# A change to a kernel

A Trainium2 kernel in raw Bass. Each change is traced through the code before it is run; then its result is given, and at the end why.

## The inputs

The reference program's inputs, by name, type and shape:

~~~text
x: float32 [50000, 160]
src: int32 [50000]
dst: int32 [50000]
edge_attr_10: float32 [50000, 10]
edge_attr_4: float32 [50000, 4]
edge_attr_8: float32 [50000, 8]
node_vec1: float32 [50000, 1]
L0_gnn_W1_s: float32 [64, 64]
L0_gnn_W1_v: float32 [32, 32]
L0_gnn_fc_w1: float32 [8, 64]
L0_gnn_fc_b1: float32 [64]
L0_gnn_fc_w2: float32 [64, 192]
L0_gnn_fc_b2: float32 [192]
L0_gnn_W2_s: float32 [96, 96]
L0_gnn_W2_v: float32 [96, 32]
L0_gnn_Wsc_s: float32 [64, 96]
L0_gnn_Wsc_v: float32 [32, 32]
L1_gnn_W_si0: float32 [64, 64]
L1_gnn_W_si1: float32 [32, 32]
L1_gnn_W_l1_0: float32 [64, 64]
L1_gnn_W_l1_1: float32 [32, 32]
L1_gnn_W_l2_00: float32 [64, 64]
L1_gnn_W_l2_10: float32 [32, 64]
L1_gnn_W_l2_01: float32 [64, 32]
L1_gnn_W_l2_11: float32 [32, 32]
L1_gnn_W_fc1: float32 [10, 100]
L1_gnn_W_fc2: float32 [100, 192]
~~~

## The kernel

This version passes the check below. Parts that the changes do not touch are left out, as marked.

~~~python
from contextlib import ExitStack
import numpy as np
import concourse.bass as bass
from concourse import mybir
F32 = mybir.dt.float32
I32 = mybir.dt.int32
BF16 = mybir.dt.bfloat16
ALU = mybir.AluOpType
ACT = mybir.ActivationFunctionType
AX = mybir.AxisListType
N = 50000
E = 50000
P = 128
MUL0, MUL1 = 64, 32
VEC = 3 * MUL1
D = MUL0 + VEC
SW = MUL0 + MUL1
BLOCKS = 4 * SW // P
WN = 2 * MUL0 + 2 * MUL1
W_SV, W_VV, W_SS, W_VS = 0, MUL0, SW, SW + MUL0
NT = 100
TILES = N // NT
PAIR = 2
NB = TILES // PAIR
RING = 8
ROW = 392
EP = P * ROW
CHUNKS = EP // P
REC = 6
LISTED = 512
TC = LISTED // P
EPS = 1e-5
PARTS = 3
HALF = P // PAIR
PARTS_X = 3
XW = PARTS_X * HALF
HE = PARTS_X * P
HN = PARTS_X * NT
AHEAD, BEHIND = 3, 9
# ... lines 40 to 45 stand in the diff
    def freed(self, depth):
        return self.n if self.serial else self.n - depth + 1
    def freed_m(self, depth):
        return self.m if self.serial else self.m - depth + 1
def main_turn(b):
    if not 0 <= b < NB:
        return None
    return Turn(b, b, b // RING, b % RING, b % 2, PAIR, False)
def run_steps(step, begin=0):
    for s in range(begin, NB + BEHIND + 1):
        step(lambda k: main_turn(s - k))
def out_cols(outw):
    def col(feature):
        return 0 if feature < SW else outw + (feature // SW - 1) * MUL1
    return [(col(k * P), col((k + 1) * P - 1) + MUL1) for k in range(BLOCKS)]
def hold(eng, sem, count):
    if isinstance(count, int) and count <= 0:
        return
    eng.wait_ge(sem, count)
def wait_apart(eng, sem, count, passed):
    if isinstance(count, int) and count <= 0:
        return
    eng.wait_ge(sem, count)
    eng.sem_inc(passed, 1)
def build(nc, x, node_a, node_col, edge_rec, dst_rows, dst_next, row_last, ee, wts, out):
    xmid = nc.dram_tensor("xmid", [N, D], F32, kind="Internal").ap()
    sources = nc.dram_tensor("sources", [2, N, D], F32, kind="Internal").ap()
    long_tab = nc.dram_tensor("long_tab", [LISTED, 4], I32, kind="Internal").ap()
    nf = ee[0].shape[0]
    ee_parts = nc.dram_tensor("ee_parts", [PARTS * nf, EP], BF16, kind="Internal").ap()
    long_num = nc.dram_tensor("long_num", [1, 1], I32, kind="Internal").ap()
    with ExitStack() as ctx:
        def sb(name, shape, dt=F32):
            return ctx.enter_context(nc.sbuf_tensor(name, shape, dt))
        def ps(name, shape, dt=F32):
            return ctx.enter_context(nc.psum_tensor(name, shape, dt))
        def sem(name):
            return ctx.enter_context(nc.semaphore(name))
# ... lines 84 to 87 left out
        w = {name: sb("w_" + name, list(ap.shape)) for name, ap in wts.items()}
        fc1_parts = sb("fc1_parts", [PARTS * PARTS * nf + PARTS, wts["fc1_0"].shape[1]], BF16)
        one_rows = sb("one_rows", [P, P], BF16)
        b2_parts = sb("b2_parts", [P, WN], BF16)
        S1 = RING + 1
        win = sb("win", [P, S1, PAIR, REC], I32)
        starts = sb("starts", [TC, P], I32)
        tile_i = sb("tile_i", [P, TC], I32)
        bound = sb("bound", [P, 2 * TC])
        full = sb("full", [P, 2 * TC])
        low = sb("low", [P, 2 * TC])
        steps = sb("steps", [P, CHUNKS])
# ... lines 100 to 102 left out
        s_list = sem("s_list")
# ... lines 104 to 107 left out
        ee_sb = sb("ee_sb", [SW, S1, PAIR, 2 * P], BF16)
        xg = sb("xg", [P, S1, PAIR, XW])
        xn = sb("xn", [P, S1, PAIR, XW])
        xo = sb("xo", [P, S1, PAIR, XW])
# ... lines 112 to 123 left out
        ev = sb("ev", [P, S1, PAIR, 2, D])
        he = sb("he", [P, 2, PARTS_X, PAIR, HALF])
        hn = sb("hn", [P, 2, PARTS_X, PAIR, HALF])
        she = sb("she", [P, S1, PAIR, 4])
        hT = sb("hT", [P, S1, HE + HN])
        hid = sb("hid", [P, 2, PAIR, P])
        xw_sb = sb("xw_sb", [P, 2, PAIR, D + WN])
        pw = sb("pw", [P, PAIR, MUL0])
        qv = sb("qv", [P, PAIR, 3, MUL1])
        tv = sb("tv", [P, 2, PAIR, MUL1])
        msg = sb("msg", [P, 2, PAIR, 4, SW])
        base = sb("base", [P, 1])
        base_i = sb("base_i", [P, 1], I32)
        dst_f = sb("dst_f", [P, 1])
        sel = sb("sel", [P, 2, PAIR, NT])
        aggT = sb("aggT", [P, 2, PAIR, BLOCKS, NT])
        fe = sb("fe", [P, 2, PAIR, 2 * SW])
        a_sb = sb("a_sb", [NT, TILES])
        long_a = sb("long_a", [NT, 1])
        hT_ps = ps("hT_ps", [P, PAIR, 512])
        xw_ps = ps("xw_ps", [P, PAIR, 512])
        agg_ps = ps("agg_ps", [P, PAIR, 512])
# ... lines 146 to 151 stand in the diff
    w, wts = v["w"], v["wts"]
    ident, iota_n, neghalf, zeros = v["ident"], v["iota_n"], v["neghalf"], v["zeros"]
    xn, xg, ee_sb, b2_parts, one_rows = v["xn"], v["xg"], v["ee_sb"], v["b2_parts"], v["one_rows"]
    dst_rows, dst_next, row_last = v["dst_rows"], v["dst_next"], v["row_last"]
    ee, ee_parts, fc1_parts = v["ee"], v["ee_parts"], v["fc1_parts"]
    long_tab, starts, agg_ps = v["long_tab"], v["starts"], v["agg_ps"]
    nf = ee[0].shape[0]
    e_buf = v["ev"][:, :, :, :, :].rearrange("p s j k c -> p (s j k c)")[:, 0:nf * ROW].rearrange("p (f r) -> p f r", r=ROW)
    e_parts = (v["hT"][:, :, :].rearrange("p s c -> p (s c)")[:, 0:PARTS * nf * ROW // 2].bitcast(BF16)
               .rearrange("p (g r) -> p g r", r=ROW))
    tile_i, bound, full, low, steps, ones, upper = (v[k] for k in ("tile_i", "bound", "full", "low", "steps", "ones", "upper"))
    iv = sb("iv", [P, 4 * P], I32)
    step_i = sb("step_i", [P, CHUNKS], I32)
    last_i = sb("last_i", [P, P], I32)
    d_i = sb("d_i", [P, 2, ROW], I32)
    scr = sb("scr", [P, 2, ROW])
    full_i = sb("full_i", [P, 2 * TC], I32)
    found_i = sb("found_i", [P, 2 * TC, ROW], I32)
# ... lines 170 to 176 stand in the diff
    s_order = sem("s_order")
    s_ee = sem("s_ee")
    s_cast = sem("s_cast")
    s_rest = sem("s_rest")
    s_parts = sem("s_parts")
    s_wparts = sem("s_wparts")
    s_stack = sem("s_stack")
    s_iota = sem("s_iota")
    s_ones = sem("s_ones")
    s_w = sem("s_w")
    s_vec = v["s_vec"]
    s_full = sem("s_full")
    s_found = [sem(f"s_found{k}") for k in range(2)]
    s_to_pe, s_from_pe = v["s_to_pe"], v["s_from_pe"]
    s_list = v["s_list"]
    nw = len(w)
    count = v["links"]
    eh = [slice(0, nf // 2), slice(nf // 2, nf)]
    with nc.Block() as block:
        @block.sync
        def _(sp):
            sp.dma_start(last_i[:, :], row_last.partition_broadcast(P)).then_inc(s_last, 16)
            sp.dma_start(e_buf[:, :, :], ee[0].rearrange("f (p r) -> p f r", p=P)).then_inc(s_ee, 16)
            sp.dma_start(d_i[:, 0, :], dst_rows).then_inc(s_order, 16)
            sp.dma_start(d_i[:, 1, :], dst_next).then_inc(s_order, 16)
            for name in w:
# ... lines 203 to 209 stand in the diff
            sp.wait_ge(s_list, 16)
            sp.wait_ge(s_parts, 16 * PARTS)
            sp.wait_ge(s_stack, 16 * (PARTS * PARTS + PARTS + PARTS * PAIR))
        @block.scalar
        def _(act):
            act.wait_ge(s_ones, 1)
            act.copy(ee_sb[:, :, :, :].rearrange("p s j (h e) -> p (s j h) e", h=2),
                     one_rows[0:SW, :].unsqueeze(1).to_broadcast([SW, 2 * PAIR * (RING + 1), P]))
            act.wait_ge(s_ee, 16)
            for g in range(PARTS):
                for k in range(2):
                    hold(act, s_rest, 2 * (g - 1) + k + 1)
                    act.copy(e_parts[:, g * nf + k * nf // 2:g * nf + (k + 1) * nf // 2, :], e_buf[:, eh[k], :]).then_inc(s_cast, 1)
            act.wait_ge(s_wparts, 1)
            for g in range(PARTS):
                for i in range(PARTS):
                    at = (g * PARTS + i) * nf
                    act.dma_start(fc1_parts[at:at + nf, :], w_parts[0:nf, g, :]).then_inc(s_stack, 16)
                at = PARTS * PARTS * nf + g
                act.dma_start(fc1_parts[at:at + 1, :], w_parts[nf:nf + 1, g, :]).then_inc(s_stack, 16)
                for j in range(PAIR):
                    act.dma_start(b2_parts[j * HALF + g:j * HALF + g + 1, :], b_parts[:, g, :]).then_inc(s_stack, 16)
        @block.gpsimd
        def _(pool):
            pool.iota(tile_i[:, :], pattern=[[P, TC]], base=0, channel_multiplier=1).then_inc(s_iota, 1)
            pool.memset(one_rows[:, :], 1.0).then_inc(s_ones, 1)
            pool.iota(iv[:, 0:P], pattern=[[1, P]], base=0, channel_multiplier=-1).then_inc(s_iota, 1)
            pool.iota(iv[:, P:P + PAIR * NT], pattern=[[1, PAIR * NT]], base=0, channel_multiplier=0).then_inc(s_iota, 1)
# ... lines 238 to 246 stand in the diff
            pool.wait_ge(s_full, 1)
            for k in range(2 * TC):
                pool.indirect_dma_start(out=found_i[:, k, :], out_offset=None, in_=dst_rows,
                                        in_offset=bass.IndirectOffsetOnAxis(ap=full_i[:, k:k + 1], axis=0)).then_inc(s_found[k // TC], 16)
        @block.vector
        def _(dve):
            def link(ins):
                count[0] += 1
                ins.then_inc(s_vec, 1)
                dve.wait_ge(s_vec, count[0])
            def remainder(g):
                for k in range(2):
                    dve.wait_ge(s_cast, 2 * g + k + 1)
                    dve.tensor_tensor(e_buf[:, eh[k], :], e_buf[:, eh[k], :], e_parts[:, g * nf + k * nf // 2:g * nf + (k + 1) * nf // 2, :],
                                      ALU.subtract).then_inc(s_rest, 1)
            dve.wait_ge(s_iota, 1)
            dve.tensor_scalar(bound[:, 0:TC], tile_i[:, :], float(NT), None, ALU.mult)
            link(dve.tensor_scalar(bound[:, TC:2 * TC], tile_i[:, :], float(NT), float(NT), ALU.mult, ALU.add))
            dve.wait_ge(s_last, 16)
            for k in range(2 * TC):
# ... lines 267 to 270 left out
            dve.wait_ge(s_iota, 4)
# ... lines 272 to 307 left out
            for k in range(2 * TC):
                dve.wait_ge(s_found[k // TC], 16 * TC)
                link(dve.tensor_scalar(scr[:, k % 2, :], found_i[:, k, :], bound[:, k:k + 1], 0.0, ALU.is_lt, ALU.add,
                                       accum_out=part[:, k:k + 1]))
            link(dve.scalar_tensor_tensor(out=low[:, :], in0=full[:, :], scalar=float(ROW), in1=part[:, :],
# ... lines 313 to 315 left out
            dve.tensor_scalar(low[:, :], low[:, :], ok[:, 0:1], None, ALU.mult).then_inc(s_to_pe, 1)
            dve.wait_ge(s_from_pe, 2)
            dve.tensor_copy(starts[:, :], agg_ps[0:TC, 1, 0:P])
        @block.tensor
        def _(pe):
            pe.wait_ge(s_to_pe, 1)
            pe.matmul(agg_ps[:, 0, 0:1], ones[:, :], bad[:, :], start=True, stop=True).then_inc(s_from_pe, 1)
            pe.wait_ge(s_to_pe, 2)
            pe.transpose(agg_ps[0:TC, 1, 0:P], low[:, 0:TC], ident[:, :]).then_inc(s_from_pe, 1)
class LongTiles:
    def __init__(self, nc, sb, sem, v):
        self.agg_ps, self.long_tab, self.long_num = v["agg_ps"], v["long_tab"], v["long_num"]
        self.tile_i, self.bound, self.low, self.steps, self.ones, self.upper, self.ok = (
            v[k] for k in ("tile_i", "bound", "low", "steps", "ones", "upper", "ok"))
        self.scr = sb("scr_long", [P, CHUNKS])
        self.num = sb("num", [P, TC])
        self.chunks = sb("chunks", [P, TC])
        self.flag = sb("flag", [P, TC])
        self.pos = sb("pos", [P, TC])
        self.run = sb("run", [P, TC + 1])
        self.rec = sb("rec", [P, TC, 4])
        self.rec_i = sb("rec_i", [P, TC, 4], I32)
        self.pos_i = sb("pos_i", [P, TC], I32)
        self.tot_i = sb("tot_i", [P, 1], I32)
        self.s_list = v["s_list"]
# ... lines 341 to 346 stand in the diff
            count[0] += 1
            ins.then_inc(self.s_vec, 1)
            dve.wait_ge(self.s_vec, count[0])
        low, num, chunks, flag, pos, run, rec, bound, ok = self.low, self.num, self.chunks, self.flag, self.pos, self.run, self.rec, self.bound, self.ok
        link(dve.tensor_tensor(num[:, :], low[:, TC:2 * TC], low[:, 0:TC], ALU.subtract))
        for k in range(TC):
            link(dve.tensor_scalar(self.scr[:, :], self.steps[:, :], num[:, k:k + 1], 0.0, ALU.is_lt, ALU.add,
                                   accum_out=chunks[:, k:k + 1]))
        link(dve.tensor_scalar(chunks[:, :], chunks[:, :], -float(CHUNKS), ok[:, 0:1], ALU.add, ALU.mult))
        link(dve.tensor_scalar(chunks[:, :], chunks[:, :], float(CHUNKS), None, ALU.add))
        link(dve.tensor_scalar(flag[:, :], chunks[:, :], 1.5, None, ALU.is_gt))
        link(dve.tensor_scalar(pos[:, :], bound[:, 0:TC], float(N) - 0.5, None, ALU.is_lt))
        dve.tensor_tensor(flag[:, :], flag[:, :], pos[:, :], ALU.mult).then_inc(self.s_to_pe, 1)
        dve.wait_ge(self.s_from_pe, 3)
        link(dve.memset(run[:, 0:1], 0.0))
        for k in range(TC):
            link(dve.tensor_tensor(run[:, k + 1:k + 2], run[:, k:k + 1], self.agg_ps[:, 1, P + k:P + k + 1], ALU.add))
        link(dve.tensor_tensor(pos[:, :], run[:, 0:TC], self.agg_ps[:, 1, 0:TC], ALU.add))
        link(dve.tensor_scalar(pos[:, :], pos[:, :], -2.0 * LISTED, None, ALU.add))
        link(dve.tensor_tensor(pos[:, :], pos[:, :], flag[:, :], ALU.mult))
        link(dve.tensor_scalar(pos[:, :], pos[:, :], 2.0 * LISTED, None, ALU.add))
        dve.tensor_copy(self.pos_i[:, :], pos[:, :])
        link(dve.tensor_scalar(run[:, TC:TC + 1], run[:, TC:TC + 1], 1.0, None, ALU.max))
        dve.tensor_copy(self.tot_i[:, :], run[:, TC:TC + 1])
        dve.tensor_copy(rec[:, :, 0], self.tile_i[:, :])
        dve.tensor_copy(rec[:, :, 1], low[:, 0:TC])
        dve.tensor_copy(rec[:, :, 2], chunks[:, :])
        link(dve.tensor_copy(rec[:, :, 3], bound[:, 0:TC]))
        dve.tensor_copy(self.rec_i[:, :, :], rec[:, :, :]).then_inc(self.s_rec, 1)
    def tensor(self, pe):
        pe.wait_ge(self.s_to_pe, 3)
        pe.matmul(self.agg_ps[:, 1, 0:TC], self.upper[:, :], self.flag[:, :], start=True, stop=True)
        pe.matmul(self.agg_ps[:, 1, P:P + TC], self.ones[:, :], self.flag[:, :], start=True, stop=True).then_inc(self.s_from_pe, 1)
    def sync(self, sp):
        sp.wait_ge(self.s_rec, 1)
        sp.dma_start(self.long_num, self.tot_i[0:1, :]).then_inc(self.s_list, 16)
    def gpsimd(self, pool, k):
        if k == 0:
            pool.wait_ge(self.s_rec, 1)
# ... lines 386 to 394 stand in the diff
    ident, iota_n, neghalf, zeros = v["ident"], v["iota_n"], v["neghalf"], v["zeros"]
    win, starts, ee_sb, xg, xn, xo = v["win"], v["starts"], v["ee_sb"], v["xg"], v["xn"], v["xo"]
    st, mv, ve, rs, nmr, he, hn, she = v["st"], v["mv"], v["ve"], v["rs"], v["nmr"], v["he"], v["hn"], v["she"]
    hT, hid, xw_sb, pw, qv, tv, msg = v["hT"], v["hid"], v["xw_sb"], v["pw"], v["qv"], v["tv"], v["msg"]
    base, base_i, sel, aggT, fe = v["base"], v["base_i"], v["sel"], v["aggT"], v["fe"]
    st2, mv2, ve2, rs2, nmr2, h2, hT2, ev = (v[k] for k in ("st2", "mv2", "ve2", "rs2", "nmr2", "h2", "hT2", "ev"))
    hT_ps, xw_ps, agg_ps, out_ps = v["hT_ps"], v["xw_ps"], v["agg_ps"], v["out_ps"]
    sources, a_sb, long_a, node_col = v["sources"], v["a_sb"], v["long_a"], v["node_col"]
    xw = D + WN
    pre_ps = hT_ps[:, :, 0:2 * D].rearrange("p j (k c) -> p j k c", k=2)
    near_ps, far_ps, hT2_ps = hT_ps[:, 0, 0:HE + NT], hT_ps[:, 1, 0:2 * NT], hT_ps[:, 1, 2 * NT:2 * NT + HN]
    if first:
        hid_ps = out_ps[:, 0, 2 * SW:2 * SW + P]
        w_ps = xw_ps[:, :, 0:xw]
    else:
        hid_ps = xw_ps[:, 1, 0:PAIR * P].rearrange("p (j e) -> p j e", j=PAIR)
        w_ps = xw_ps[:, 0, 0:PAIR * WN].rearrange("p (j c) -> p j c", j=PAIR)
    sums_ps = [agg_ps, agg_ps if first else hT_ps]
    rows_ps = [out_ps] if first else [out_ps[:, h, 0:PAIR * D].rearrange("p (j c) -> p j c", j=PAIR) for h in range(2)]
    deep = 1 if first else 2
    edge_rec, long_tab, long_num, ee = v["edge_rec"], v["long_tab"], v["long_num"], v["ee_parts"] if layer == 0 else v["ee"][1]
    nrow = ee.shape[0]
    krad = PARTS * nrow + PARTS if first else SW
    ee_all = ee_sb[:, :, :, 0:P] if first else ee_sb[:, :, :, :].bitcast(F32)
    fc1 = v["fc1_parts"] if first else w["fc1_"]
    hidden = 64 if first else 100
    one_rows, b2_parts = v["one_rows"], v["b2_parts"]
    S1 = RING + 1
    long_tiles = v["long_tiles"]
    outw = SW if first else MUL0
    def sem(name):
# ... lines 426 to 432 stand in the diff
    raw_stats = sem_first("raw_stats")
    mv_ready = sem_first("mv_ready")
    ve_ready = sem_first("ve_ready")
    rs_ready = sem_first("rs_ready")
    he_ready = sem_first("he_ready")
    nmr_ready = sem_first("nmr_ready")
    raw_stats2 = sem_first("raw_stats2")
    mv2_ready = sem_first("mv2_ready")
    ve2_ready = sem_first("ve2_ready")
    rs2_ready = sem_first("rs2_ready")
    nmr2_ready = sem_first("nmr2_ready")
    h2_ready = sem_first("h2_ready")
    hT2_done = sem_first("hT2_done")
    hT2_copied = sem_first("hT2_copied")
    pre_done = sem_first("pre_done")
    ev_ready = sem_first("ev_ready")
    she_ready = sem_first("she_ready")
    hn_ready = sem_first("hn_ready")
    xo_ready = sem_first("xo_ready")
    hT_done = sem_first("hT_done")
# ... lines 453 to 465 left out
    sel_ready = sem("sel_ready")
    agg_done = sem("agg_done")
    agg_closed = sem("agg_closed")
    aggT_copied = sem("aggT_copied")
    out_done = sem("out_done")
    gates_ready = sem_first("gates_ready")
    gated_ready = sem_first("gated_ready")
    rows_ready = sem("rows_ready")
    base_added = None if first else sem("base_added")
    base_in = sem("base_in")
    passed = sem("passed")
    per_store = 48 if first else 16
    def node_attr(t, j):
        return long_a[:, 0:1] if t.serial else a_sb[:, t.n * PAIR + j:t.n * PAIR + j + 1]
    def harmonics(t):
        return she[:, t.slot, 0:t.tiles, :] if first else win[:, t.slot, 0:t.tiles, 2:REC].bitcast(F32)
    def rows_of(dram, t):
        return dram[bass.ds(t.n * (PAIR * NT), PAIR * NT), :].rearrange("(j p) c -> p j c", p=NT)
    def in_parts(row):
        return row.rearrange("p (c m) -> p c m", c=PARTS_X)
    def wait_hT(eng, done, t, behind):
        eng.wait_ge(done, t.n + 1 if t.serial else min(t.n + behind + 1, NB))
# ... lines 488 to 497 stand in the diff
                chunk(Turn(before + NB, f + NB, before, RING, 0, 1, True), record, j)
# ... lines 499 to 504 stand in the diff
            def load_tile(t, j, start):
                sp.dma_start(win[:, t.slot, j, :], edge_rec[bass.ds(start, P), :]).then_inc(win_in[t.slot], 16)
                rows = ee[:, bass.ds(start, P)]
                if first:
                    rows = rows.unsqueeze(0).to_broadcast([PARTS, nrow, P])
                sp.dma_start(ee_all[0:PARTS * nrow if first else nrow, t.slot, j, :], rows).then_inc(win_in[t.slot], 16)
            cols = new_dram.shape[1]
            def load_waits(t):
                hold(sp, sel_ready, t.freed(RING))
                if first:
                    hold(sp, she_ready, t.freed(RING))
                    hold(sp, xo_ready, t.freed(RING))
                else:
                    hold(sp, msg_ready, t.freed(RING))
                hold(sp, hid_done, t.freed(RING))
            def step(T):
# ... lines 521 to 526 stand in the diff
                        sp.load(regs, starts[k:k + 1, c:c + RING * PAIR])
                    first_edge = [sp.snap(regs[t.slot * PAIR + j], min_val=0, max_val=EP - P) for j in range(PAIR)]
                    load_waits(t)
                    for j in range(PAIR):
                        load_tile(t, j, first_edge[j])
                    if first:
                        sp.dma_start(xn[0:NT, t.slot, :, 0:D], rows_of(node_rows, t)).then_inc(xn_in[t.slot], 16)
                if (t := T(0)) and not first:
# ... lines 535 to 555 stand in the diff
                    sp.dma_start(ev[0:NT, RING, 0, 0, :], node_rows[bass.ds(tile * NT, NT), :]).then_inc(xn_in[RING], 16)
                    sp.dma_start(ev[0:NT, RING, 0, 1, :], sources[1, bass.ds(tile * NT, NT), :]).then_inc(xn_in[RING], 16)
                return tile, start
            def chunk(t, record, j):
                tile, start = record
                sp.wait_ge(agg_done, t.n)
                load_waits(t)
                load_tile(t, 0, sp.snap(edge, min_val=0, max_val=EP - P))
                sp.reg_add(edge, edge, P)
# ... lines 565 to 570 stand in the diff
                    for k in range(2):
# ... lines 572 to 577 stand in the diff
                wait_apart(pool, win_in[t.slot], (t.uses + 1) * (32 * t.tiles), passed)
                wait_apart(pool, he_ready if first else msg_ready, t.freed(RING), passed)
                for j in range(t.tiles):
                    pool.indirect_dma_start(out=xg[:, t.slot, j, 0:D], out_offset=None, in_=edge_rows,
                                            in_offset=bass.IndirectOffsetOnAxis(ap=win[:, t.slot, j, 0:1], axis=0)
                                            ).then_inc(xg_in[t.slot], 16)
            def rstd(t):
                b = t.tiles
                hold(pool, hn_ready, t.freed(2))
                hold(pool, she_ready, t.freed(2))
                wait_apart(pool, mv_ready, t.n + 1, passed)
                pool.tensor_scalar(ve[:, :, 0:b], mv[:, t.half, :, 0:b, 1], EPS, None, ALU.add).then_inc(ve_ready, 1)
                pool.wait_ge(ve_ready, t.n + 1)
                pool.tensor_tensor(rs[:, t.half, :, 0:b], ve[:, :, 0:b],
                                   neghalf[:, 0:2 * b].rearrange("p (a b) -> p a b", a=2), ALU.pow).then_inc(rs_ready, 1)
            def rstd2(t):
                b = t.tiles
                hold(pool, h2_ready, t.freed_m(2))
                hold(pool, nmr2_ready, t.freed_m(2))
                wait_apart(pool, mv2_ready, t.m + 1, passed)
                pool.tensor_scalar(ve2[:, 0:b], mv2[:, t.half, 0:b, 1], EPS, None, ALU.add).then_inc(ve2_ready, 1)
                pool.wait_ge(ve2_ready, t.m + 1)
                pool.tensor_tensor(rs2[:, t.half, 0:b], ve2[:, 0:b], neghalf[0:NT, 0:b], ALU.pow).then_inc(rs2_ready, 1)
            def step(T):
                if t := T(-1):
                    gather(t)
                if (u := T(LIST_AT)) and first and u.n < TC:
                    long_tiles.gpsimd(pool, u.n)
# ... lines 606 to 609 left out
            run_steps(step, -1)
# ... lines 611 to 619 left out
        def _(dve):
            def stats(t):
# ... lines 622 to 624 left out
                for k, (rows, r) in enumerate(((xg, P), (xn, NT))):
                    for j in range(b):
                        ins = dve.bn_stats(st[0:r, t.half, k, j, :], rows[0:r, t.slot, j, 0:D])
# ... lines 628 to 636 left out
            def edge_h(t):
# ... lines 638 to 641 left out
                mean = mv[:, t.half, 0, 0:b, 0:1].unsqueeze(1).to_broadcast([P, PARTS_X, b, HALF])
                dve.tensor_tensor(he[:, t.half, :, 0:b, :], xg[:, t.slot, 0:b, :].rearrange(parts, c=PARTS_X), mean,
                                  ALU.subtract).then_inc(he_ready, 1)
            def residual(t):
                b = t.tiles
                if not t.serial:
                    hold(dve, stored[t.slot], t.uses * per_store)
                dve.wait_ge(hn_ready, t.n + 1)
                parts = "p j (c m) -> p j c m"
                dve.tensor_tensor(xo[0:NT, t.slot, 0:b, :].rearrange(parts, c=PARTS_X), xn[0:NT, t.slot, 0:b, :].rearrange(parts, c=PARTS_X),
                                  hn[0:NT, t.half, :, 0:b, :].rearrange("p c j m -> p j c m"), ALU.add).then_inc(xo_ready, 1)
            def add_base(t):
                b = t.tiles
                dve.wait_ge(xn_in[t.slot], (t.m - (NB - 1)) * 32 if t.serial else (t.uses + 1) * 32)
                if not t.serial:
                    hold(dve, stored[t.slot], t.uses * per_store)
                dve.tensor_tensor(xo[0:NT, t.slot, 0:b, 0:D], ev[0:NT, t.slot, 0:b, 0, :], ev[0:NT, t.slot, 0:b, 1, :],
                                  ALU.add).then_inc(base_added, 1)
            def scales(t):
# ... lines 661 to 666 left out
                hold(dve, scaled_ready, t.freed(RING))
                dve.tensor_tensor(she[:, t.slot, 0:b, :], win[:, t.slot, 0:b, 2:REC].bitcast(F32), r.unsqueeze(2).to_broadcast([P, b, 4]),
                                  ALU.mult).then_inc(she_ready, 1)
            def one_hot(t):
                b = t.tiles
                dve.wait_ge(win_in[t.slot], (t.uses + 1) * (32 * b))
                hold(dve, agg_done, t.freed(2))
                if t.serial:
                    dve.wait_ge(base_set, t.m - (NB - 1))
                    dve.tensor_copy(dst_f[:, :], win[:, t.slot, 0, 1:2]).then_inc(dst_ready, 1)
                    dve.wait_ge(dst_ready, t.uses + 1)
                    ins = dve.tensor_scalar(sel[:, t.half, 0, :], iota_n[:, 0, :], dst_f[:, 0:1], base[:, 0:1], ALU.subtract, ALU.is_equal)
                else:
                    rows = win[:, t.slot, 0:b, 1:2].to_broadcast([P, b, NT])
                    ins = dve.scalar_tensor_tensor(out=sel[:, t.half, 0:b, :], in0=iota_n[:, 0:b, :], scalar=float(t.n * PAIR * NT), in1=rows,
                                                   op0=ALU.add, op1=ALU.is_equal)
                ins.then_inc(sel_ready, 1)
            def operands(t):
                b = t.tiles
                xs = xw_sb[:, t.half, 0:b, 0:D] if first else xg[:, t.slot, 0:b, 0:D]
                x_s = xs[:, :, 0:MUL0]
                x_v = xs[:, :, MUL0:D].rearrange("p j (c m) -> p j c m", c=3)
                wt = xw_sb[:, t.half, 0:b, D:D + WN]
                e1 = harmonics(t)[:, :, 1:4].unsqueeze(3)
                return b, x_s, x_v, wt, e1
            def products(t):
# ... lines 693 to 696 left out
                else:
                    dve.wait_ge(xg_in[t.slot], (t.uses + 1) * (16 * b))
                    dve.wait_ge(win_in[t.slot], (t.uses + 1) * (32 * b))
# ... lines 700 to 703 left out
                dve.tensor_tensor(msg[:, t.half, 0:b, 1:4, 0:MUL0], pw[:, 0:b, :].unsqueeze(2).to_broadcast([P, b, 3, MUL0]),
# ... lines 705 to 707 left out
            def messages(t):
# ... lines 709 to 713 left out
                dve.tensor_tensor(msg[:, t.half, 0:b, 1:4, MUL0:SW], x_v,
                                  wt[:, :, W_VS:WN].unsqueeze(2).to_broadcast([P, b, 3, MUL1]), ALU.mult)
# ... lines 716 to 718 left out
            def gated_vectors(t):
# ... lines 720 to 723 left out
                dve.tensor_tensor(g[:, :, SW:2 * SW].rearrange("p j (c m) -> p j c m", c=3),
                                  o[:, :, SW:2 * SW].rearrange("p j (c m) -> p j c m", c=3),
                                  g[:, :, 0:MUL1].unsqueeze(2).to_broadcast([NT, b, 3, MUL1]), ALU.mult).then_inc(gated_ready, 1)
            def new_rows(t):
                b = t.tiles
                if first:
# ... lines 730 to 732 left out
                    dve.tensor_tensor(xo[0:NT, t.slot, 0:b, 0:D], xo[0:NT, t.slot, 0:b, 0:D], g[:, :, MUL1:2 * SW],
                                      ALU.add).then_inc(rows_ready, 1)
                else:
                    dve.wait_ge(out_done, t.m + 1)
                    dve.wait_ge(base_added, t.m + 1)
                    for j in range(b):
                        ins = dve.scalar_tensor_tensor(out=xo[0:NT, t.slot, j, 0:D], in0=rows_ps[t.half][0:NT, j, :],
                                                       scalar=node_attr(t, j), in1=xo[0:NT, t.slot, j, 0:D],
                                                       op0=ALU.mult, op1=ALU.add)
                    ins.then_inc(rows_ready, 1)
            def stats2(t):
                dve.wait_ge(rows_ready, t.m + 1)
                for j in range(t.tiles):
                    ins = dve.bn_stats(st2[:, j, :], xo[0:NT, t.slot, j, 0:D])
# ... lines 747 to 760 left out
            def step(T):
# ... lines 762 to 788 left out
            if first:
                long_tiles.vector(dve)
            run_steps(step)
            def load(f):
                dve.wait_ge(base_in, f * 32 + 32)
                dve.tensor_scalar(base[:, 0:1], base_i[:, :], -1.0, None, ALU.mult).then_inc(base_set, 1)
# ... lines 795 to 816 left out
            second_pass(dve, load, chunk, finish)
        @block.scalar
        def _(act):
# ... lines 820 to 835 left out
            def copy_hT(t):
                b = t.tiles
                act.wait_ge(hT_done, t.n + 1)
                hold(act, out_done, t.freed_m(RING))
                hold(act, xw_done, t.freed(RING))
                act.activation(hT[:, t.slot, 0:HE + NT], near_ps, ACT.Relu)
                act.copy(hT[:, t.slot, HE + NT:HE + HN], far_ps).then_inc(hT_copied, 1)
            def copy_xw(t):
# ... lines 844 to 846 left out
                if first:
                    act.copy(xw_sb[:, t.half, 0:b, 0:D + W_SS], xw_ps[:, 0:b, 0:D + W_SS]).then_inc(xw_copied, 1)
                    act.wait_ge(she_ready, t.n + 1)
                else:
                    act.copy(xw_sb[:, t.half, 0:b, D:D + W_SS], w_ps[:, 0:b, 0:W_SS]).then_inc(xw_copied, 1)
                    act.wait_ge(win_in[t.slot], (t.uses + 1) * (32 * b))
                for j in range(b):
                    ins = act.activation(xw_sb[:, t.half, j, D + W_SS:D + WN], w_ps[:, j, xw - SW:xw] if first else w_ps[:, j, W_SS:WN],
                                         ACT.Copy, scale=harmonics(t)[:, j, 0:1])
                ins.then_inc(scaled_ready, 1)
            def copy_agg(t):
                b = t.tiles
                if t.serial:
                    act.wait_ge(agg_closed, t.m - (NB - 1))
# ... lines 861 to 873 left out
            def store(t):
                act.wait_ge(rows_ready, t.m + 1)
                act.dma_start(rows_of(new_dram, t), xo[0:NT, t.slot, :, 0:D]).then_inc(stored[t.slot], 16)
            def node_h2(t):
                act.wait_ge(nmr2_ready, t.m + 1)
                hold(act, hT2_done, t.freed_m(1))
                for j in range(t.tiles):
                    ins = act.activation(h2[:, :, j, :], in_parts(xo[0:NT, t.slot, j, :]), ACT.Relu, bias=nmr2[:, t.half, j:j + 1],
                                         scale=rs2[:, t.half, j:j + 1])
                ins.then_inc(h2_ready, 1)
            def copy_hT2(t):
                b = t.tiles
                act.wait_ge(hT2_done, t.m + 1)
                wait_hT(act, hT_done, t, PRE - 2)
                hold(act, pre_done, t.freed_m(1))
                act.copy(hT2[:, :], hT2_ps).then_inc(hT2_copied, 1)
            def scale_pre(t):
                act.wait_ge(pre_done, t.m + 1)
                for j in range(t.tiles):
                    ins = act.activation(ev[0:NT, t.slot, j, :, :], pre_ps[0:NT, j, :, :], ACT.Copy, scale=node_attr(t, j))
                ins.then_inc(ev_ready, 1)
            def step(T):
                if (t := T(PRE)) and first:
                    copy_hT2(t)
                if (t := T(2)) and first:
                    copy_hT(t)
                if t := T(4):
                    copy_agg(t)
                if (t := T(7)) and first:
                    node_h2(t)
                if (t := T(1)) and first:
                    node_h(t)
                if (t := T(PRE)) and first:
                    scale_pre(t)
                if t := T(5):
                    gates(t)
                if t := T(2):
# ... lines 911 to 916 stand in the diff
            def chunk(t, record, j):
                hidden_act(t)
                if first:
                    node_h(t)
                    copy_hT(t)
                copy_xw(t)
            def finish(t, record, f):
                copy_agg(t)
                gates(t)
                if first:
                    node_h2(t)
                    copy_hT2(t)
                    act.wait_ge(base_in, f * 32 + 32)
                    scale_pre(t)
            second_pass(act, lambda f: None, chunk, finish)
        @block.tensor
        def _(pe):
            def pair_cols(rows):
                return rows.rearrange("p j m -> p (j m)")
            def tile_rows(j):
# ... lines 937 to 939 left out
            def transposes(t):
                hold(pe, hT_copied, t.freed(1))
                hold(pe, ev_ready, t.m if t.serial else t.n - (PRE - 1) + 1)
# ... lines 943 to 950 left out
            def radial(t):
                pe.wait_ge(win_in[t.slot], (t.uses + 1) * (32 * t.tiles))
# ... lines 953 to 955 left out
                for j in range(t.tiles):
                    if first:
                        ins = pe.matmul(hid_ps, fc1[:, j * HALF:j * HALF + P], ee_all[0:krad, t.slot, j, :], start=j == 0, stop=j == t.tiles - 1)
                    else:
                        ins = pe.matmul(hid_ps[0:fc1.shape[1], j, :], fc1[:, :], ee_all[0:krad, t.slot, j, :], start=True, stop=True)
                ins.then_inc(hid_done, 1)
            def edges(t):
# ... lines 963 to 966 left out
                if first:
                    for c in range(PARTS_X):
                        c0, c1 = c * MUL0, min((c + 1) * MUL0, D)
# ... lines 970 to 972 left out
                    for j in range(t.tiles):
                        r = tile_rows(j)
                        pe.matmul(w_ps[:, j, D:D + WN], one_rows[r, :], b2_parts[r, :], start=True, stop=False)
                for j in range(t.tiles):
                    if first:
                        r = tile_rows(j)
                        ins = pe.matmul(w_ps[:, j, D:D + WN], hid[r, t.half, 0, :], w["fc2_"][r, :], start=False, stop=True)
# ... lines 980 to 982 left out
            def sums(t):
                flat = msg[:, :, :, :, :].rearrange("p h j c m -> p h j (c m)")
                pe.wait_ge(msg_ready, t.n + 1)
                pe.wait_ge(sel_ready, t.n + 1)
# ... lines 987 to 993 left out
            def outputs(t):
                pe.wait_ge(aggT_copied, t.m + 1)
                hold(pe, rows_ready, t.freed_m(deep))
                if first:
                    pe.wait_ge(hid_ready, t.n + 1 if t.serial else min(t.n + BESIDE, NB))
                rows = rows_ps[0 if first else t.half]
                for j in range(t.tiles):
                    for k, (c0, c1) in enumerate(out_cols(outw)):
                        fresh = k == 0 and (first or j == 0)
                        ins = pe.matmul(rows[0:NT, j, c0:c1], aggT[:, t.half, j, k, :], w[f"out{k}_"][:, :],
# ... lines 1004 to 1012 left out
            def transposes2(t):
                pe.wait_ge(h2_ready, t.m + 1)
                hold(pe, hT2_copied, t.freed_m(1))
                hold(pe, ev_ready, t.m)
                wait_hT(pe, hT_copied, t, PRE - 3)
# ... lines 1018 to 1020 left out
            def pre(t):
                pe.wait_ge(hT2_copied, t.m + 1)
                wait_hT(pe, hT_copied, t, PRE - 2)
                for c in range(PARTS_X):
                    c0, c1 = c * MUL0, min((c + 1) * MUL0, D)
# ... lines 1026 to 1031 left out
            def step(T):
# ... lines 1033 to 1036 left out
                if (t := T(PRE)) and first:
# ... lines 1038 to 1046 left out
            if first:
                long_tiles.tensor(pe)
            run_steps(step)
            def load(f):
                pe.wait_ge(aggT_copied, f + NB)
                pe.matmul(agg_ps[:, 0, 0:BLOCKS * NT], zeros[:, 0:P], zeros[:, 0:BLOCKS * NT], start=True, stop=False, skip_group_check=True)
# ... lines 1053 to 1065 left out
            second_pass(pe, load, chunk, finish)
def kernel(**inputs):
# ... lines 1068 to 1073 left out
    xa = np.zeros((N, D), np.float32)
# ... lines 1075 to 1077 left out
    arrays["node_a"] = a["node_vec1"].reshape(TILES, NT).T
    arrays["node_col"] = a["node_vec1"]
    edge_rec = np.zeros((EP, REC), np.int32)
    edge_rec[:, 1] = N
    edge_rec[:E, 0] = a["src"]
    edge_rec[:E, 1] = a["dst"]
    edge_rec[:E, 2:] = a["edge_attr_4"].view(np.int32)
    arrays["edge_rec"] = edge_rec
    dst = np.full((EP + 1,), N, np.int32)
    dst[:E] = a["dst"]
    arrays["dst_rows"] = dst[:EP].reshape(P, ROW)
    arrays["dst_next"] = dst[1:].reshape(P, ROW)
    arrays["row_last"] = dst[:EP].reshape(P, ROW)[:, ROW - 1]
    for layer, name in enumerate(("edge_attr_8", "edge_attr_10")):
        t = np.zeros((a[name].shape[1], EP), np.float32)
        t[:, :E] = a[name].T
        arrays[f"ee{layer}"] = t
# ... lines 1095 to 1098 left out
    def out_blocks(layer, scalars, vectors):
        outw = scalars.shape[1]
# ... lines 1101 to 1104 left out
        return {f"out{k}_{layer}": t[k * P:(k + 1) * P, c0:c1] for k, (c0, c1) in enumerate(out_cols(outw))}
# ... lines 1106 to 1108 left out
    def below(m):
        t = np.zeros((SW, m.shape[1]), np.float32)
        t[:m.shape[0]] = m
# ... lines 1112 to 1132 left out
    ap = {k[3:]: nc.dram_tensor(k, v.shape, mybir.dt.from_np(v.dtype), kind="ExternalInput").ap() for k, v in arrays.items()}
    out = nc.dram_tensor("out", (N, D), F32, kind="ExternalOutput").ap()
    build(nc, ap["x"], ap["node_a"], ap["node_col"], ap["edge_rec"], ap["dst_rows"], ap["dst_next"], ap["row_last"], [ap["ee0"], ap["ee1"]],
# ... lines 1136 to 1138 left out
    res = np.zeros((N, D), np.float32)
# ... lines 1140 to 1142 left out
~~~

## The check

Each version is built for the chip and then run in the instruction-level simulator with its race detector on. The run must end, and the outputs must be finite and agree with the reference within bounds. A version can fail by a data race, a semaphore race, a deadlock, NaN or inf, wrong values, a read of memory that it has not written, or a refusal by the build. The simulator fills memory that was never written with NaN and refuses most reads of bytes that still belong to an earlier tile.

## Change 1, to the kernel above

~~~diff
--- before.py
+++ after.py
@@ -40,6 +40,7 @@
 PRE = 8
 BESIDE = 4
 LIST_AT = 40
+LAST = 6
 class Turn:
     def __init__(self, n, m, uses, slot, half, tiles, serial):
         self.n, self.m, self.uses, self.slot, self.half, self.tiles, self.serial = n, m, uses, slot, half, tiles, serial
@@ -146,6 +147,7 @@
         out_ps = ps("out_ps", [P, PAIR, 512])
         setup(nc, ctx, sb, sem, dict(locals()))
         long_tiles = LongTiles(nc, sb, sem, dict(locals()))
+        win_sems = [[sem(f"win_in{k}_{layer}") for k in range(S1)] for layer in range(2)]
         for layer, (node_rows, edge_rows, new_dram) in enumerate([(x, x, xmid), (xmid, sources[0], out)]):
             one_layer(nc, ctx, layer, node_rows, edge_rows, new_dram, dict(locals()))
 def setup(nc, ctx, sb, sem, v):
@@ -170,7 +172,7 @@
     part = sb("part", [P, 2 * TC])
     bad = sb("bad", [P, 1])
     ok = v["ok"]
-    dflt = sb("dflt", [1, 4], I32)
+    dflt = sb("dflt", [LISTED // 32, 32, 4], I32)
     w_parts = sb("w_parts", [nf + 1, PARTS, wts["fc1_0"].shape[1]], BF16)
     b_parts = sb("b_parts", [1, PARTS, WN], BF16)
     s_last = sem("s_last")
@@ -203,7 +205,7 @@
                 sp.dma_start(w[name][:, :], wts[name]).then_inc(s_w, 16)
             sp.dma_start(v["a_sb"][:, :], v["node_a"]).then_inc(s_w, 16)
             sp.wait_ge(s_iota, 5)
-            sp.dma_start(long_tab[0:1, :], dflt[:, :]).then_inc(s_list, 16)
+            sp.dma_start(long_tab.rearrange("(a b) c -> a b c", b=32), dflt[:, :, :]).then_inc(s_list, 16)
             for g in range(PARTS):
                 sp.wait_ge(s_cast, 2 * (g + 1))
                 sp.dma_start(ee_parts[g * nf:(g + 1) * nf, :].rearrange("f (p r) -> p f r", p=P), e_parts[:, g * nf:(g + 1) * nf, :]).then_inc(s_parts, 16)
@@ -238,9 +240,9 @@
             pool.iota(step_i[:, :], pattern=[[P, CHUNKS]], base=0, channel_multiplier=0).then_inc(s_iota, 1)
             pool.memset(neghalf[:, :], -0.5)
             pool.memset(zeros[:, :], 0.0)
-            pool.memset(dflt[:, 0:2], 0)
-            pool.memset(dflt[:, 2:3], 1)
-            pool.memset(dflt[:, 3:4], 0).then_inc(s_iota, 1)
+            pool.memset(dflt[:, :, 0:2], 0)
+            pool.memset(dflt[:, :, 2:3], 1)
+            pool.memset(dflt[:, :, 3:4], 0).then_inc(s_iota, 1)
             pool.memset(xn[:, :, :, D:XW], 0.0)
             pool.memset(xg[:, :, :, D:XW], 0.0)
             pool.memset(v["mv"][:, :, :, :, :], 0.0)
@@ -341,6 +343,8 @@
         self.s_vec, self.links, self.s_to_pe, self.s_from_pe = v["s_vec"], v["links"], v["s_to_pe"], v["s_from_pe"]
         self.s_rec = sem("s_rec")
         self.s_scat = sem("s_scat")
+        self.s_table = sem("s_table")
+        self.table = v["ev"][P - 1:P].rearrange("p s j k c -> p (s j k c)")[:, 0:4 * LISTED + 1].bitcast(I32)
     def vector(self, dve):
         count = self.links
         def link(ins):
@@ -386,9 +390,16 @@
         pool.indirect_dma_start(out=self.long_tab, out_offset=bass.IndirectOffsetOnAxis(ap=self.pos_i[:, k:k + 1], axis=0),
                                 in_=self.rec_i[:, k, :], in_offset=None,
                                 bounds_check=LISTED - 1, oob_is_err=False).then_inc(self.s_scat, 16)
-    def listed(self, eng):
-        eng.wait_ge(self.s_list, 32)
-        eng.wait_ge(self.s_scat, 16 * TC)
+    def copy_list(self, sp):
+        sp.wait_ge(self.s_list, 32)
+        sp.wait_ge(self.s_scat, 16 * TC)
+        sp.dma_start(self.table[:, 0:4 * LISTED], self.long_tab.rearrange("a b -> (a b)").unsqueeze(0)).then_inc(self.s_table, 16)
+        sp.dma_start(self.table[:, 4 * LISTED:4 * LISTED + 1], self.long_num).then_inc(self.s_table, 16)
+    def count(self, eng):
+        eng.wait_ge(self.s_table, 32)
+        return eng.value_load(self.table[:, 4 * LISTED:4 * LISTED + 1], min_val=1, max_val=TILES)
+    def field(self, eng, f, k, low, high):
+        return eng.value_load(self.table[:, bass.ds(f * 4 + k, 1)], min_val=low, max_val=high)
 def one_layer(nc, ctx, layer, node_rows, edge_rows, new_dram, v):
     first = layer == 0
     w = {k[:-1]: t for k, t in v["w"].items() if k.endswith(str(layer))}
@@ -426,7 +437,7 @@
         return ctx.enter_context(nc.semaphore(f"{name}{layer}"))
     def sem_first(name):
         return sem(name) if first else None
-    win_in = [sem(f"win_in{k}_") for k in range(S1)]
+    win_in = v["win_sems"][layer]
     xn_in = [sem(f"xn_in{k}_") for k in range(S1)]
     xg_in = [sem(f"xg_in{k}_") for k in range(S1)]
     stored = [sem(f"stored{k}_") for k in range(S1)]
@@ -488,10 +499,9 @@
     def second_pass(eng, load, chunk, finish):
         q = eng.alloc_register(f"chunks_before{layer}")
         eng.reg_mov(q, 0)
-        long_tiles.listed(eng)
-        n_long = eng.value_load(long_num, min_val=1, max_val=TILES)
+        n_long = long_tiles.count(eng)
         with eng.Fori(0, n_long) as f:
-            n_chunks = eng.value_load(long_tab[bass.ds(f, 1), 2:3], min_val=1, max_val=CHUNKS)
+            n_chunks = long_tiles.field(eng, f, 2, 1, CHUNKS)
             record = load(f)
             with eng.Fori(0, n_chunks) as j:
                 before = eng.snap(q, min_val=0, max_val=TILES * CHUNKS)
@@ -499,6 +509,11 @@
                 eng.reg_add(q, q, 1)
             done = eng.snap(q, min_val=1, max_val=TILES * CHUNKS)
             finish(Turn(done + (NB - 1), f + NB, done - 1, RING, 0, 1, True), record, f)
+    def store_rows(eng, t):
+        eng.wait_ge(ev_ready, t.m + 1)
+        eng.dma_start(rows_of(new_dram, t), xo[0:NT, t.slot, :, 0:D]).then_inc(stored[t.slot], 16)
+        for k in range(2):
+            eng.dma_start(rows_of(sources[k], t), ev[0:NT, t.slot, :, k, :]).then_inc(stored[t.slot], 16)
     with nc.Block() as block:
         @block.sync
         def _(sp):
@@ -521,6 +536,8 @@
                 t = T(-AHEAD)
                 if (u := T(LIST_AT)) and first and u.n == 0:
                     long_tiles.sync(sp)
+                if (u := T(LIST_AT)) and first and u.n == LIST_AT:
+                    long_tiles.copy_list(sp)
                 if t:
                     if t.slot == 0:
                         k, c = divmod(t.n * PAIR, P)
@@ -535,21 +552,17 @@
                     hold(sp, base_added, t.freed_m(RING))
                     sp.dma_start(ev[0:NT, t.slot, :, 0, :], rows_of(node_rows, t)).then_inc(xn_in[t.slot], 16)
                     sp.dma_start(ev[0:NT, t.slot, :, 1, :], rows_of(sources[1], t)).then_inc(xn_in[t.slot], 16)
-                if (t := T(PRE + 1)) and first:
-                    sp.wait_ge(ev_ready, t.m + 1)
-                    sp.dma_start(rows_of(new_dram, t), xo[0:NT, t.slot, :, 0:D]).then_inc(stored[t.slot], 16)
-                    for k in range(2):
-                        sp.dma_start(rows_of(sources[k], t), ev[0:NT, t.slot, :, k, :]).then_inc(stored[t.slot], 16)
+                if (t := T(PRE + 1)) and first and t.n < NB - LAST:
+                    store_rows(sp, t)
             regs = [sp.alloc_register(f"first_edge{layer}_{k}") for k in range(RING * PAIR)]
-            run_steps(step, -AHEAD)
-            for k in range(RING):
-                sp.wait_ge(stored[k], per_store * len(range(k, NB, RING)))
+            if not first:
+                sp.load(regs, starts[0:1, 0:RING * PAIR])
+            run_steps(step, -AHEAD if first else 0)
             edge = sp.alloc_register(f"edge{layer}")
             def load(f):
-                tile = sp.value_load(long_tab[bass.ds(f, 1), 0:1], min_val=0, max_val=TILES - 1)
-                start = sp.value_load(long_tab[bass.ds(f, 1), 1:2], min_val=0, max_val=EP - P)
+                tile = long_tiles.field(sp, f, 0, 0, TILES - 1)
+                start = long_tiles.field(sp, f, 1, 0, EP - P)
                 sp.reg_mov(edge, start)
-                sp.wait_ge(sel_ready, NB)
                 sp.dma_start(base_i[:, :], long_tab[bass.ds(f, 1), 3:4].partition_broadcast(P)).then_inc(base_in, 16)
                 sp.dma_start(long_a[:, :], node_col[bass.ds(tile * NT, NT), :]).then_inc(base_in, 16)
                 if not first:
@@ -565,6 +578,8 @@
                 if first:
                     sp.dma_start(xn[0:NT, t.slot, 0, 0:D], node_rows[bass.ds(tile * NT, NT), :]).then_inc(xn_in[t.slot], 16)
             def finish(t, record, f):
+                for k in range(RING):
+                    sp.wait_ge(stored[k], per_store * len(range(k, NB, RING)))
                 sp.wait_ge(ev_ready if first else rows_ready, t.m + 1)
                 sp.dma_start(new_dram[bass.ds(record[0] * NT, NT), :], xo[0:NT, t.slot, 0, 0:cols]).then_inc(stored[RING], 16)
                 if first:
@@ -572,6 +587,13 @@
                         sp.dma_start(sources[k, bass.ds(record[0] * NT, NT), :], ev[0:NT, t.slot, 0, k, :]).then_inc(stored[RING], 16)
                 wait_apart(sp, stored[RING], f * per_store + per_store, passed)
             second_pass(sp, load, chunk, finish)
+            if first:
+                sp.load(regs, starts[0:1, 0:RING * PAIR])
+                for n in range(AHEAD):
+                    for j in range(PAIR):
+                        edge = sp.snap(regs[n * PAIR + j], min_val=0, max_val=EP - P)
+                        sp.dma_start(win[:, n, j, :], edge_rec[bass.ds(edge, P), :]).then_inc(v["win_sems"][1][n], 16)
+                        sp.dma_start(ee_sb[:, :, :, :].bitcast(F32)[0:v["ee"][1].shape[0], n, j, :], v["ee"][1][:, bass.ds(edge, P)]).then_inc(v["win_sems"][1][n], 16)
         @block.gpsimd
         def _(pool):
             def gather(t):
@@ -911,6 +933,8 @@
                     copy_xw(t)
                 if t := T(1):
                     hidden_act(t)
+                if (t := T(PRE)) and first and t.n >= NB - LAST:
+                    store_rows(act, t)
                 if (t := T(6)) and not first:
                     store(t)
             run_steps(step)
~~~

### Trace

1. The diff, hunk by hunk.
 - `LAST = 6` is added.
 - The `win_in` semaphores of both layers are made before the layers, as `win_sems`.
 - `dflt` grows from [1, 4] to [16, 32, 4], and its DMA now fills all 512 rows of `long_tab`. Three memsets follow the new shape.
 - `LongTiles` gains `s_table` and `table`, a view of `ev` on partition 127. `listed` becomes `copy_list`, `count` and `field`.
 - `second_pass` reads its registers from `table`.
 - `store_rows` is factored out. `sync` keeps turns below 244, and `scalar` stores turns 244 to 249 at `T(PRE)`.
 - Layer 1 `sync` starts at step 0. Its turns 0 to 2 (`win`, `ee_sb`) are loaded at the end of layer 0.
 - The `stored` waits move into `finish`, and `sp.wait_ge(sel_ready, NB)` goes.

2. `dflt`. `long_tab.rearrange("(a b) c -> a b c", b=32)` is [16, 32, 4], equal to `dflt`. The memsets cover columns 0:2, 2:3 and 3:4, so every word is written. Only the last increments `s_iota`. Do the earlier ones finish first? All 16 partitions belong to Q7 core 0 in the Trainium skill's GPSIMD page, and a core works through its instructions one after another. `sp.wait_ge(s_iota, 5)` covers them. Growth is 496 bytes per partition, which is small.

3. Does the table copy read unwritten DRAM? `copy_list` reads all 2048 words. The default DMA wrote them, and setup waits `s_list` 16. Scatters overwrite listed rows, and `s_scat` 16 * 4 = 64 is waited. `s_list` 32 needs the `long_num` DMA as well. Both sources are complete.

4. When does the copy run? `T(LIST_AT)` with n 40 is step 80. The pool scatters at steps 40 to 43. By step 79 `sync` has issued loads to turn 82, so the pool is not starved while `sync` waits. No cycle forms there.

5. Where does `table` lie? `ev` has 9 * 2 * 2 * 160 = 5760 fp32 columns, and 2049 are used on partition 127. Setup's `e_buf` covers that partition, but setup is an earlier block. In the layers each printed `ev` access is `ev[0:NT, ...]`, partitions 0 to 99, whether by DMA, activation or vector. Nothing printed overwrites partition 127. In `field` the largest index is 499 * 4 + 2 = 1998, inside 2049. Field 2 is chunks, 0 the tile and 1 the start, as `rec` is filled. The count sits at 2048.

6. Is each register read ordered? Every engine enters through `long_tiles.count(eng)`, which waits `s_table` 32, and exactly two DMAs raise it. The remaining DRAM reader, the `base_i` DMA on column 3, is on `sync`, which already waited for the scatters. A register load from SBUF already occurs in `sp.load(regs, starts[...])`. The row is 8 KiB in one partition, shapes [1, 2048] on both sides.

7. Stores on two engines. Turn 243 is the last on `sync`; 244 to 249 use slots 4, 5, 6, 7, 0, 1. On `scalar`, step s = n + 8 does `scale_pre` first, then `store_rows`, whose `ev_ready` wait at n + 1 covers completion of the activation. The last is step 257, inside the range to 259. `xo` was finished before `ev_ready` through `rows_ready`, `nmr2_ready`, `h2_ready` and the matmuls.

8. Can `stored[k]` now be met by the wrong increments? Turn 244 has uses 30, and `residual` waits 30 * 48 = 1440, the sum of turns 4 to 236 in slot 4. The increments of 244 follow its own residual through `xo` and `ev_ready`, so they cannot help that wait. The final wait is 48 * 31 = 1488 for slot 4, the full total; for slot 0 it is 48 * 32 = 1536. Each needs every increment, from either issuer.

9. Moved waits. What did the pre-pass `stored` waits guard? A serial tile rewrites rows of `new_dram` and `sources` stored in the main pass. In `finish` the same waits precede those three DMAs. Serial loads use slot 8 and read `x` in layer 0, or `xmid` and `sources` in layer 1, none stored in the same layer. `n_long` is at least 1, so `finish` always runs, and layer 0 cannot end with its main stores unwaited.

10. Removed `sel_ready` wait. It stood before the `base_i` and `long_a` DMAs. Those buffers serve serial turns only. At f = 0 no reader in the layer precedes them. At f = 1, `finish` has waited for `ev_ready` or `rows_ready`, which come after `base`, the one-hot and the `node_attr` reads. Layer 1's `ev[0:NT, RING]` is read by `add_base`, before `rows_ready`. `chunk` keeps its own `agg_done` wait and load waits.

11. Prefetch against layer 0 readers. It writes `win` and `ee_sb` slots 0 to 2, last used by turns 248, 249 and 242. At least one serial chunk ran on `sync`: `agg_done` 250, `sel_ready`, `she_ready`, `xo_ready` and `hid_done` 250 or more. The gather's offset reads ended before `xg_in`, which feeds statistics and then these counts. The PE reads of `ee_sb` ended by `hid_done`. Serial turns use slot 8.

12. Prefetch against layer 1. Registers 0 to 5 come from `starts[0:1, 0:16]`, the same values the old turn 0 loaded. Each slot gets 2 tiles * 2 DMAs * 16 = 64, and the first wait is (0 + 1) * 64. At step 0 `T(-3)` is turn 3, which reads `regs[6]` and `regs[7]`, loaded just before; turn 8 reloads. `sync` skips steps -3 to -1, where it did only loads. Turn 8 adds to slot 0 after the first `msg_ready`, which needs the turn 0 waits. The middle turn 128 is unchanged: slot 0, uses 16, wait 1088.

13. Does the wide fp32 view read something unwritten? `krad` is 96. The DMA writes rows 0 to 9; rows 10 to 95 still hold bf16 ones or layer 0 parts, finite, as for later slots. The printed target equals layer 1's `ee_all[0:nrow, n, j, :]`.

14. Names. Rebinding `edge` in `sync` comes after `second_pass` has traced `load` and `chunk`, so they used the register. `win_sems` exists before `dict(locals())` is taken for a layer. Only `s_table` is a new semaphore in number. Register pressure from six more snaps cannot be counted from the printed lines.

15. Forecast. The riskiest new access is the early write of `win` and `ee_sb` slots 0 to 2 for layer 1. It is closed by the serial chunk's `sp.wait_ge(agg_done, t.n)` with `load_waits(t)`, and by the unchanged `win_in` waits of 64. The table on partition 127 is closed by `eng.wait_ge(self.s_table, 32)`. No fault follows from the printed lines; what remains is builder limits on registers and two engines raising `stored`. The version should pass.

Verdict before the run: it passes the check (chance of passing: 82 in 100).

### Result

The version passed the check. It also gave the right result on a Trainium2 chip.

## Why change 1 passed

A near version read memory that it had not written, or went out of bounds:

~~~text
RuntimeError: Attempt to read data for DRAM tensor long_tab accessed memory that's partially uninitialized
~~~

From that version to this one:

~~~diff
--- before.py
+++ after.py
@@ -173,5 +173,5 @@
     bad = sb("bad", [P, 1])
     ok = v["ok"]
-    dflt = sb("dflt", [1, 4], I32)
+    dflt = sb("dflt", [LISTED // 32, 32, 4], I32)
     w_parts = sb("w_parts", [nf + 1, PARTS, wts["fc1_0"].shape[1]], BF16)
     b_parts = sb("b_parts", [1, PARTS, WN], BF16)
@@ -206,5 +206,5 @@
             sp.dma_start(v["a_sb"][:, :], v["node_a"]).then_inc(s_w, 16)
             sp.wait_ge(s_iota, 5)
-            sp.dma_start(long_tab[0:1, :], dflt[:, :]).then_inc(s_list, 16)
+            sp.dma_start(long_tab.rearrange("(a b) c -> a b c", b=32), dflt[:, :, :]).then_inc(s_list, 16)
             for g in range(PARTS):
                 sp.wait_ge(s_cast, 2 * (g + 1))
@@ -241,7 +241,7 @@
             pool.memset(neghalf[:, :], -0.5)
             pool.memset(zeros[:, :], 0.0)
-            pool.memset(dflt[:, 0:2], 0)
-            pool.memset(dflt[:, 2:3], 1)
-            pool.memset(dflt[:, 3:4], 0).then_inc(s_iota, 1)
+            pool.memset(dflt[:, :, 0:2], 0)
+            pool.memset(dflt[:, :, 2:3], 1)
+            pool.memset(dflt[:, :, 3:4], 0).then_inc(s_iota, 1)
             pool.memset(xn[:, :, :, D:XW], 0.0)
             pool.memset(xg[:, :, :, D:XW], 0.0)
~~~

The easiest place to break was the new bulk read. `copy_list` moves all of `long_tab`, 512 rows of 4 words, into `table`, while the scatters write only listed rows: `pos` for an unflagged tile becomes `2.0 * LISTED` = 1024, past `bounds_check=LISTED - 1`, so its record is dropped. The line that keeps the read whole is `sp.dma_start(long_tab.rearrange("(a b) c -> a b c", b=32), dflt[:, :, :])`, 16 * 32 = 512 rows from a `dflt` whose three memsets cover columns 0:2, 2:3 and 3:4. Setup waits `s_list` 16 for it, before any scatter.

The near version kept `long_tab[0:1, :]` with `dflt` [1, 4]. Row 0 alone was sure to be written, and its message says a read of `long_tab` was "partially uninitialized". The message does not name the reading instruction; the DMA in `copy_list` is the likely one, since the differing lines are only the default fill. In the kernel before the change, per-row reads `long_tab[bass.ds(f, 1), 2:3]` touched only rows below `n_long`, which scatters or the row 0 default had written, so the short fill was enough. The rule, that a DMA may not read unwritten DRAM words, comes from the check and the message.

The trace in hindsight. The forecast was right. Step 3 decided it: "the default DMA wrote them" names the line that separates this version from the near one. Step 15 nevertheless ranked the early `win` and `ee_sb` writes as riskiest; those are closed by steps 11 and 12, whose 64 per slot (2 tiles * 2 DMAs * 16) recounts correctly. The other counts, 1440, 1488, 1536, 1088 and index 1998, also hold. Step 2 took the partition map with start 0, which fits `dflt`. Step 14 left the register count open as not countable from the printed lines; the pass settles it, as well as the build's acceptance of two engines raising `stored`. Step 5 rests on the printed `ev` accesses only.

To carry over. When per-row reads of a scattered DRAM table become one bulk copy, check that an earlier, ordered write fills every row of the copied range, including the rows whose scatters the bounds check drops.
